# A change to a kernel

A Trainium2 kernel in raw Bass. Each change is traced through the code before it is run; then its result is given, and at the end why.

## The inputs

From the reference program:

~~~python
kernel_name = 'mk_recurrent_d1_jaxref_r8_cbadb0'
_drawn_inputs = setup_inputs
def setup_inputs(seed: int=0):
    np.random.seed(seed)
    _w = jnp.asarray
    def _L0_attn_setup():
        import jax, jax.numpy as jnp
        import numpy as np
        import math
        D_MODEL = 128
        D_QUERY = 64
        key = jax.random.key(seed)
        k1, k2, k3, k4 = jax.random.split(key, 4)
        X = jax.random.normal(k1, (4, 512, D_MODEL), dtype=jnp.float32)
        Wq = jax.random.normal(k2, (D_MODEL, D_QUERY), dtype=jnp.float32) * (1.0 / math.sqrt(D_MODEL))
        Wk = jax.random.normal(k3, (D_MODEL, D_QUERY), dtype=jnp.float32) * (1.0 / math.sqrt(D_MODEL))
        Wv = jax.random.normal(k4, (D_MODEL, D_MODEL), dtype=jnp.float32) * (1.0 / math.sqrt(D_MODEL))
        return {'X': X, 'Wq': Wq, 'Wk': Wk, 'Wv': Wv}
    _L0_attn_in = _L0_attn_setup()
    def _L0_ffn_setup():
        import jax, jax.numpy as jnp
        import numpy as np
        D = 128
        H = 512
        E = 8
        B, N = (2, 256)
        key = jax.random.key(seed)
        ks = jax.random.split(key, 5)
        x = jax.random.normal(ks[0], (B, N, D), dtype=jnp.float32)
        W1 = jax.random.normal(ks[1], (E, D, H), dtype=jnp.float32) / np.sqrt(D)
        W2 = jax.random.normal(ks[2], (E, H, D), dtype=jnp.float32) / np.sqrt(H)
        Wg = jax.random.normal(ks[3], (D, E), dtype=jnp.float32) / np.sqrt(D)
        bg = jax.random.normal(ks[4], (E,), dtype=jnp.float32) * 0.01
        return {'x': x, 'W1': W1, 'W2': W2, 'Wg': Wg, 'bg': bg}
    _L0_ffn_in = _L0_ffn_setup()
    _d = {'L0_attn_X': _L0_attn_in['X'], 'L0_attn_Wq': _L0_attn_in['Wq'], 'L0_attn_Wk': _L0_attn_in['Wk'], 'L0_attn_Wv': _L0_attn_in['Wv'], 'L0_ffn_W1': _L0_ffn_in['W1'], 'L0_ffn_W2': _L0_ffn_in['W2'], 'L0_ffn_Wg': _L0_ffn_in['Wg'], 'L0_ffn_bg': _L0_ffn_in['bg']}
    _x0 = _d['L0_attn_X']
    _d['L0_attn_X'] = jax.random.normal(jax.random.fold_in(jax.random.key(seed), 1), (32, 256, 128), dtype=_x0.dtype)
    del _x0
    return _d
def setup_inputs(seed=0):
    import zlib
    import numpy as np
    out = dict(_drawn_inputs(seed))
    spreads = {}
    factors = {'L0_ffn_bg': 6.415}
    for name, (base, spread) in spreads.items():
        noise = np.random.default_rng([zlib.crc32(name.encode()), seed]).standard_normal(out[name].shape)
        drawn = base * np.exp(spread * noise) if base else spread * noise
        out[name] = jnp.asarray(drawn.astype(out[name].dtype))
    for name, factor in factors.items():
        out[name] = (out[name] * factor).astype(out[name].dtype)
    return out
~~~

## The kernel

This version passes the check below. Parts that the changes do not touch are left out, as marked.

~~~python
from contextlib import ExitStack
import concourse.bass as bass
from concourse import mybir
P = 128
ALU = mybir.AluOpType
ACT = mybir.ActivationFunctionType
F32 = mybir.dt.float32
F16 = mybir.dt.float16
I32 = mybir.dt.int32
AX = mybir.AxisListType
EPS = 1e-5
BIG = 3.0e38
XN_SCALE = 1024.0
W_TOP = 16384.0
def pipeline(eng, count, unroll, warm, stages):
    last = count + max(lag for lag, _ in stages)
    lo = -(-warm // unroll) * unroll
    turns = max(0, (count - lo) // unroll)
    hi = lo + turns * unroll
    def peeled(s):
        for lag, step in stages:
            k = s - lag
            if 0 <= k < count:
                step(k, k // unroll, k % unroll, k)
    for s in range(min(lo, last) if turns else last):
        peeled(s)
    if turns:
        with eng.Fori(0, turns) as t:
            for j in range(unroll):
                for lag, step in stages:
                    k = lo + j - lag
                    step(t * unroll + k, t + k // unroll, k % unroll, k)
        for s in range(hi, last):
            peeled(s)
def routed_block(nc, X, Wq, Wk, Wv, W1, W2, Wg, bg, out):
    B, T, D = X.shape
    DQ = Wq.shape[1]
    E, _, H = W1.shape
    TOKENS = B * T
    NT = TOKENS // P
    TB = T // P
    GROUP = 4
    NG = NT // GROUP
    HC = H // P
    SLOTS = NT + E
    PAIRS = NT // 2 + E - 1
    VOID = 1 << TOKENS.bit_length()
    NPAD = SLOTS - NT
    ROW = 3 * D + 1
    VW = D + E
# ... lines 51 to 56 left out
    buf = nc.dram_tensor("sorted_rows", (SLOTS * P, ROW), F32, kind="Internal").ap()
    ctx = ExitStack()
    with ctx:
        def sb(name, shape, dt=F32):
            return ctx.enter_context(nc.sbuf_tensor(name, shape, dt))
        def sem(name):
            return ctx.enter_context(nc.semaphore(name))
# ... lines 64 to 66 left out
        v_all = sb("v_all", [P, NT * VW])
        w1_all = sb("w1_all", [P, E * H])
        w1_hi = [sb(f"w1_hi{c}", [P, E * P], F16) for c in range(HC)]
        w1_lo = [sb(f"w1_lo{c}", [P, E * P], F16) for c in range(HC)]
# ... lines 71 to 79 left out
        mask = sb("mask", [P, 2 * P])
# ... lines 81 to 85 left out
        rstd_all = sb("rstd_all", [P, NT])
        shift_all = sb("shift_all", [P, NT])
# ... lines 88 to 92 left out
        def in_work(*shape):
            size = 1
            for n in shape:
                size *= n
            view = work[:, taken[0]:taken[0] + size]
            taken[0] += size
            if len(shape) == 2:
                return view.rearrange("p (a b) -> p a b", a=shape[0])
            return view
# ... lines 102 to 108 left out
        before = sb("before", [P, E])
# ... lines 110 to 121 left out
        ids = sb("ids", [P, NT, 2], I32)
# ... lines 123 to 141 left out
        w_sum = sb("w_sum", [P, HC])
# ... lines 143 to 146 left out
        h_scale = sb("h_scale", [P, 1])
        RB = 4
        y_sb = sb("y_sb", [P, 2, T])
        masked = in_work(2, 3 * P)
        neg_max = sb("neg_max", [P, 2, TB])
        probs = xnT_ring[:, :, 0:3 * P]
        prob_sum = sb("prob_sum", [P, 4, TB])
        inv_sum = sb("inv_sum", [P, 2, TB])
        probsT = sb("probsT", [P, 2, 3 * P])
        rows = in_work(RB * TB, ROW + 1)
        RC = 8
        tile_in = x_all[:, 0:RC * 2 * ROW].rearrange("p (s h r) -> p s h r", s=RC, h=2)
        xs_hi = sb("xs_hi", [P, 2, 2 * P], F16)
# ... lines 160 to 167 left out
        bank = [ctx.enter_context(nc.psum_tensor(f"bank{i}", [P, 512], F32)) for i in range(8)]
        w_loaded = sem("w_loaded")
        w1_loaded = sem("w1_loaded")
# ... lines 171 to 184 left out
        shift_ready = sem("shift_ready")
        xnT_done = sem("xnT_done")
        xnT_ready = sem("xnT_ready")
        xnT_stored = sem("xnT_stored")
        v_done = sem("v_done")
        v_ready = sem("v_ready")
        route_step = sem("route_step")
        counts_in = sem("counts_in")
        counts_done = sem("counts_done")
        w_summed_up = sem("w_summed_up")
        places_ready = sem("places_ready")
        experts_ready = sem("experts_ready")
        pair_rows_ready = sem("pair_rows_ready")
        voids_ready = sem("voids_ready")
        pads_ready = sem("pads_ready")
        w_summed = sem("w_summed")
        scale_ready = sem("scale_ready")
# ... lines 202 to 205 left out
        scores_done = sem("scores_done")
        masked_ready = sem("masked_ready")
        probs_ready = sem("probs_ready")
        probsT_done = sem("probsT_done")
        probsT_ready = sem("probsT_ready")
        att_done = sem("att_done")
        inv_ready = sem("inv_ready")
        row_x = [sem(f"row_x{i}") for i in range(RB)]
        row_xn = sem("row_xn")
        row_ids = sem("row_ids")
        row_att = sem("row_att")
        row_sent = [sem(f"row_sent{i}") for i in range(RB)]
        pads_sent = sem("pads_sent")
        in_loaded = [sem(f"in_loaded{i}") for i in range(RC)]
        xsT_done = sem("xsT_done")
        xs_hi_ready = sem("xs_hi_ready")
# ... lines 222 to 230 left out
        out_sent = [sem(f"out_sent{i}") for i in range(RC)]
        def steady(eng, *waits):
            counts = [n if isinstance(n, int) else eng.to_reg(n) for _, n in waits]
            eng.wait_ge(consts_ready, 3)
            for (s, _), n in zip(waits, counts):
                eng.wait_ge(s, n)
        block = ctx.enter_context(nc.Block())
        @block.sync
        def _(sp):
            def load_x(g, turn, slot, least):
                if least >= 4:
                    sp.wait_ge(x_loaded[slot], 16 * turn)
                sp.dma_start(x_all[:, bass.ds(g * (GROUP * D), GROUP * D)],
                             x_tiles[:, bass.ds(g * GROUP, GROUP), :]).then_inc(x_loaded[slot], 16)
            def load_row_x(i, turn, slot, least):
                if least >= RB:
                    sp.wait_ge(row_sent[slot], 16 * TB * turn)
                sp.dma_start(rows[:, slot * TB:(slot + 1) * TB, 0:D],
                             x_tiles[:, bass.ds(i * TB, TB), :]).then_inc(row_x[slot], 16)
            def load_pair(k, turn, slot, least):
                if least >= RC:
                    sp.wait_ge(out_sent[slot], 32 * turn)
                row = nc.values_load(pair_row_i[0:1, bass.ds(k, 1)], engines=[sp.engine], min_val=0,
                                     max_val=(SLOTS - 2) * P,
                                     skip_runtime_bounds_check_because="at most the last pair's row")
                sp.dma_start(tile_in[:, slot, :, :],
                             buf[bass.ds(row, 2 * P), :].rearrange("(h p) r -> p h r", p=P)
                             ).then_inc(in_loaded[slot], 16)
            def load_rest(g, turn, slot, least):
                if least >= 2:
                    load_x(g, turn, slot, least)
            for g in range(2):
                load_x(g, 0, g, 0)
            sp.dma_start(wvg[:, 0:D], Wv).then_inc(w_loaded, 16)
            sp.dma_start(wvg[:, D:VW], Wg).then_inc(w_loaded, 16)
            sp.dma_start(wq_sb[:, :], Wq).then_inc(w_loaded, 16)
            sp.dma_start(wk_sb[:, :], Wk).then_inc(w_loaded, 16)
            sp.dma_start(bg_sb[:, :], bg_row.partition_broadcast(P)).then_inc(w_loaded, 16)
            pipeline(sp, NG, 4, 4, [(0, load_rest)])
            sp.dma_start(w1_all[:, :].rearrange("p (e h) -> p e h", e=E), w1_dram).then_inc(w1_loaded, 16)
            for i in range(RB):
                load_row_x(i, 0, i, i)
            for c in range(HC):
                sp.dma_start(w2_sb[c][:, :].rearrange("p (e d) -> p e d", d=D),
                             w2_dram[:, :, c, :]).then_inc(w2_loaded, 16)
            pipeline(sp, B - RB, RB, 0, [(0, lambda i, turn, slot, least: load_row_x(
                i + RB, turn + 1, slot, least + RB))])
            sp.wait_ge(pads_sent, 16 * NPAD)
            for slot in range(RB):
                sp.wait_ge(row_sent[slot], 16 * TB * (B // RB))
            sp.wait_ge(pair_rows_ready, 1)
            pipeline(sp, PAIRS, RC, RC, [(0, load_pair)])
            for slot in range(RC):
                sp.wait_ge(out_sent[slot], 32 * len(range(slot, PAIRS, RC)))
        @block.gpsimd
        def _(pool):
            pool.memset(neg_half[:, :], -0.5)
            pool.memset(ones[:, :], 1.0)
            pool.memset(ident[:, :], 0.0).then_inc(const_step, 1)
            pool.memset(mask[:, :], 0.0).then_inc(const_step, 1)
            pool.memset(below[:, :], 1.0).then_inc(const_step, 1)
            pool.wait_ge(const_step, 3)
# ... lines 293 to 296 left out
            pool.affine_select(out=below[:, :], in_=below[:, :], compare_op=ALU.is_gt, fill=0.0,
                               base=0, pattern=[[1, P]], channel_multiplier=-1).then_inc(consts_ready, 1)
            pool.iota(ids[:, :, 0], pattern=[[P, NT]], base=0, channel_multiplier=1).then_inc(consts_ready, 1)
            pool.memset(zeros[:, :], 0.0)
            pool.memset(pad_row[:, 0:3 * D], 0.0)
# ... lines 302 to 306 left out
            pool.iota(pair_no[:, :], pattern=[[1, PAIRS + 2]], base=-1, channel_multiplier=0,
                      allow_small_or_imprecise_dtypes=True).then_inc(consts_ready, 1)
            def rstd_of(g, turn, slot, least):
                steady(pool, (moments_ready, g + 1))
                pool.tensor_scalar(var_eps[:, slot, :], moments[:, slot, :, 1], EPS, None,
                                   ALU.add).then_inc(eps_added, 1)
                pool.wait_ge(eps_added, g + 1)
                pool.tensor_tensor(rstd[:, slot, :], var_eps[:, slot, :], neg_half[:, :],
# ... lines 315 to 317 left out
                pool.tensor_scalar(neg_rstd[:, slot, :], rstd[:, slot, :], -1.0, None,
                                   ALU.mult).then_inc(negated, 1)
                pool.wait_ge(negated, g + 1)
                pool.tensor_tensor(shift_all[:, bass.ds(g * GROUP, GROUP)], moments[:, slot, :, 0],
                                   neg_rstd[:, slot, :], ALU.mult).then_inc(shift_ready, 1)
            pool.wait_ge(consts_ready, 3)
            pipeline(pool, NG, 4, 4, [(0, rstd_of)])
            pool.wait_ge(pads_ready, 1)
            for m in range(NPAD):
                pool.indirect_dma_start(out=buf[:, :], in_=pad_row[:, :], in_offset=None,
                                        out_offset=bass.IndirectOffsetOnAxis(ap=pad_i[:, m:m + 1], axis=0),
                                        bounds_check=SLOTS * P - 1,
                                        oob_is_err=False).then_inc(pads_sent, 16)
            def send(i, turn, slot, least):
                steady(pool, (row_x[slot], 16 * (turn + 1)), (row_xn, i + 1), (row_ids, i + 1),
                       (row_att, i + 1))
                for h in range(TB):
                    r = rows[:, slot * TB + h, :]
                    pool.indirect_dma_start(
                        out=buf[:, :], in_=r[:, 0:ROW], in_offset=None,
                        out_offset=bass.IndirectOffsetOnAxis(ap=r[:, ROW:ROW + 1].bitcast(I32), axis=0),
                        bounds_check=SLOTS * P - 1, oob_is_err=False).then_inc(row_sent[slot], 16)
            pipeline(pool, B, RB, RB, [(0, send)])
            def send_out(k, turn, slot, least):
                steady(pool, (out_ready, k + 1), (ids_ready, k + 1))
                for h in range(2):
                    pool.indirect_dma_start(
                        out=out_rows, in_=tile_out[:, slot, h, :], in_offset=None,
                        out_offset=bass.IndirectOffsetOnAxis(ap=out_ids[:, slot, h:h + 1], axis=0),
                        bounds_check=TOKENS - 1, oob_is_err=False).then_inc(out_sent[slot], 16)
            pipeline(pool, PAIRS, RC, RC, [(0, send_out)])
        @block.scalar
        def _(act):
            act.wait_ge(wT_done, 2)
            act.copy(wqT[:, :], bank[7][0:DQ, 0:P]).then_inc(wT_copied, 1)
            act.copy(wkT[:, :], bank[7][0:DQ, P:2 * P]).then_inc(wT_copied, 1)
            act.wait_ge(a_done, 1)
            act.copy(a_sb[:, :], bank[7][:, 2 * P:3 * P]).then_inc(a_ready, 1)
            def xnT_out(g, turn, slot, least):
                act.wait_ge(xnT_done, g + 1)
                if least >= 2:
                    act.wait_ge(v_done, g - 1)
                act.copy(xnT_ring[:, slot % 2, :], bank[slot % 2][:, :]).then_inc(xnT_ready, 1)
                act.copy(xnT_all[:, bass.ds(g * (GROUP * P), GROUP * P)],
                         bank[slot % 2][:, :]).then_inc(xnT_stored, 1)
            def v_out(g, turn, slot, least):
                act.wait_ge(v_done, g + 1)
                for h in range(2):
                    last = act.copy(v_all[:, bass.ds(g * (GROUP * VW) + h * 2 * VW, 2 * VW)],
                                    bank[2 + 2 * (slot % 2) + h][:, 0:2 * VW])
                last.then_inc(v_ready, 1)
            pipeline(act, NG, 4, 4, [(0, xnT_out), (1, v_out)])
            act.wait_ge(w1_loaded, 16)
            for q in range(HC):
                last = act.activation(w1_lo[q][:, :], w1_all[:, q * E * P:(q + 1) * E * P], ACT.Abs,
                                      accum_out=w_sum[:, q:q + 1])
            last.then_inc(w_summed, 1)
            act.wait_ge(shift_ready, NG)
            def y_out(i, turn, slot, least):
                act.wait_ge(y_done, i + 1)
                if least >= 2:
                    act.wait_ge(scores_done, i - 1)
                act.copy(y_sb[:, slot % 2, :],
                         bank[6 + slot % 2][:, 0:T]).then_inc(y_ready, 1)
            def softmax(i, turn, slot, least):
                s = slot % 2
                act.wait_ge(masked_ready, i + 1)
                if least >= 2:
                    act.wait_ge(probsT_done, i - 1)
                if least >= 4:
                    act.wait_ge(inv_ready, i - 3)
                act.activation(probs[:, s, 0:P], masked[:, s, 0:P], ACT.Exp, bias=neg_max[:, s, 0:1],
                               scale=-1.0, accum_out=prob_sum[:, slot, 0:1])
                act.activation(probs[:, s, P:3 * P], masked[:, s, P:3 * P], ACT.Exp, bias=neg_max[:, s, 1:2],
                               scale=-1.0, accum_out=prob_sum[:, slot, 1:2]).then_inc(probs_ready, 1)
            def rest(i, turn, slot, least):
                if least >= RB:
                    act.wait_ge(row_sent[slot], 16 * TB * turn)
                act.wait_ge(row_x[slot], 16 * (turn + 1))
                for h in range(TB):
                    last = act.activation(rows[:, slot * TB + h, D:2 * D], rows[:, slot * TB + h, 0:D],
                                          ACT.Identity, bias=shift_all[:, bass.ds(i * TB + h, 1)],
                                          scale=rstd_all[:, bass.ds(i * TB + h, 1)])
                last.then_inc(row_xn, 1)
                if least == 0:
                    act.wait_ge(scale_ready, 1)
                act.activation(w1_hi[slot][:, bass.ds(turn * P, P)], w1_all[:, bass.ds(i * P, P)], ACT.Copy,
                               scale=w_scale[:, 0:1]).then_inc(hi_ready, 1)
            pipeline(act, B, 4, 8, [(0, y_out), (1, softmax), (2, rest)])
            def gelu(k, turn, slot, least):
                s = slot % 2
                if least >= 2:
                    act.wait_ge(down_done, k - 1)
                for q in range(2):
                    act.wait_ge(up_done, 2 * k + q + 1)
                    act.activation(hidden[:, s, 2 * q:2 * q + 2, :].rearrange("p c t -> p (c t)"),
                                   bank[2 * s + q][:, :], ACT.Gelu_apprx_tanh,
                                   scale=h_scale[:, 0:1]).then_inc(hidden_ready, 1)
            def tanh(k, turn, slot, least):
                s = slot % 2
                act.wait_ge(down_done, k + 1)
                if least >= 2:
                    act.wait_ge(gate_ready, k - 1)
                act.activation(tanh_y[:, s, :], bank[4 + s][:, 0:2 * D], ACT.Tanh,
                               scale=0.5).then_inc(tanh_ready, 1)
            pipeline(act, PAIRS, 4, 4, [(0, gelu), (1, tanh)])
        @block.vector
        def _(dve):
            def stats_of(g, turn, slot, least):
# ... lines 427 to 429 left out
                for j in range(GROUP):
                    last = dve.bn_stats(stats[:, slot % 2, j, :],
                                        x_all[:, bass.ds(g * (GROUP * D) + j * D, D)])
                last.then_inc(stats_done, 1)
                if least >= 4:
                    dve.wait_ge(xn_ready, g - 3)
                    dve.wait_ge(shift_ready, g - 3)
                steady(dve, (stats_done, g + 1))
                for j in range(GROUP):
                    last = dve.bn_aggr(moments[:, slot, j, :], stats[:, slot % 2, j, :])
                last.then_inc(moments_ready, 1)
            def normalise(g, turn, slot, least):
                dve.wait_ge(rstd_ready, g + 1)
                dve.wait_ge(moments_ready, g + 1)
                if least >= 2:
                    dve.wait_ge(xnT_done, g - 1)
                for j in range(GROUP):
                    last = dve.tensor_scalar(xn_ring[:, slot % 2, j * D:(j + 1) * D],
                                             x_all[:, bass.ds(g * (GROUP * D) + j * D, D)],
                                             moments[:, slot, j, 0:1], rstd[:, slot, j:j + 1],
                                             ALU.subtract, ALU.mult)
                last.then_inc(xn_ready, 1)
            dve.wait_ge(consts_ready, 3)
            pipeline(dve, NG, 4, 4, [(0, stats_of), (1, normalise)])
            steps = [0]
            def then(ins):
                steps[0] += 1
                ins.then_inc(route_step, 1)
                dve.wait_ge(route_step, steps[0])
            lg = logits.rearrange("p (n e) -> p n e", e=E)
            chosen_flat = chosen[:, :, :].rearrange("p e n -> p (e n)")
            running_flat = running[:, :, :].rearrange("p e n -> p (e n)")
            by_tile = chosen[:, :, :].rearrange("p e n -> p n e")
            run_by_tile = running[:, :, :].rearrange("p e n -> p n e")
            dve.wait_ge(v_ready, NG)
            dve.wait_ge(consts_ready, 5)
            dve.wait_ge(w_loaded, 80)
# ... lines 467 to 474 left out
                                   best[:, :, None].broadcast_to([P, NT, E]), ALU.is_equal))
            then(dve.tensor_tensor_scan(running_flat, zeros[:, :], chosen_flat, 0.0, ALU.add, ALU.add))
            dve.memset(before[:, 0:1], 0.0)
            then(dve.tensor_copy(before[:, 1:E], running[:, 0:E - 1, NT - 1]))
            then(dve.tensor_tensor(row_tot[:, :], running[:, :, NT - 1], before[:, :], ALU.subtract))
            dve.engine_nop().then_inc(counts_in, 1)
            dve.wait_ge(w_summed_up, 1)
            then(dve.tensor_reduce(w_top[:, :], bank[4][:, 0:P], AX.X, ALU.max))
            then(dve.tensor_scalar(w_top[:, :], w_top[:, :], 1e-30, None, ALU.max))
            then(dve.tensor_scalar(w_pow[:, :].bitcast(I32), w_top[:, :].bitcast(I32), 0x7F800000, None,
                                   ALU.bitwise_and))
            then(dve.reciprocal(w_recip[:, :], w_pow[:, :]))
            then(dve.tensor_scalar(h_scale[:, :], w_pow[:, :], 1.0 / (W_TOP * XN_SCALE), None, ALU.mult))
            dve.tensor_scalar(w_scale[:, :], w_recip[:, :], W_TOP, None, ALU.mult).then_inc(scale_ready, 1)
            dve.wait_ge(counts_done, 1)
            lower = bank[5][:, 0:E]
# ... lines 491 to 501 left out
            then(dve.tensor_reduce(pos_f[:, :], run_by_tile, AX.X, ALU.add))
            dve.tensor_copy(ids[:, :, 1], pos_f[:, :]).then_inc(places_ready, 1)
            then(dve.tensor_tensor_scan(cum_total[:, :], zeros[:, 0:E], total[:, :], 0.0, ALU.add, ALU.add))
            then(dve.tensor_tensor(cum_total[:, :], cum_total[:, :], total[:, :], ALU.subtract))
# ... lines 506 to 508 left out
            then(dve.tensor_tensor(pad_ge[:, :, :], pad_ge[:, :, :],
                                   total[:, None, :].broadcast_to([P, NPAD, E]), ALU.mult))
            then(dve.tensor_reduce(pad_f[:, :], pad_ge[:, :, :], AX.X, ALU.add))
            dve.tensor_tensor(pad_i[:, :], pad_f[:, :], pad_no[:, :], ALU.add).then_inc(pads_ready, 1)
            dve.wait_ge(scale_ready, 1)
            dve.wait_ge(places_ready, 1)
            def mask_max(i, turn, slot, least):
                s = slot % 2
                if least >= 2:
                    dve.wait_ge(probs_ready, i - 1)
                steady(dve, (scores_done, i + 1))
                dve.tensor_tensor_reduce(masked[:, s, 0:P], bank[s][:, 0:P], mask[:, P:2 * P],
                                         -(DQ ** -0.5), BIG, ALU.add, ALU.min, neg_max[:, s, 0:1])
                dve.tensor_tensor_reduce(masked[:, s, P:3 * P], bank[s][:, P:3 * P], mask[:, :],
                                         -(DQ ** -0.5), BIG, ALU.add, ALU.min,
                                         neg_max[:, s, 1:2]).then_inc(masked_ready, 1)
            def probsT_out(i, turn, slot, least):
                s = slot % 2
                dve.wait_ge(probsT_done, i + 1)
                if least >= 2:
                    dve.wait_ge(att_done, i - 1)
                dve.tensor_copy(probsT[:, s, :], bank[2 + s][:, 0:3 * P]).then_inc(probsT_ready, 1)
            def att_out(i, turn, slot, least):
                s = slot % 2
                dve.wait_ge(probs_ready, i + 1)
                if least >= 2:
                    dve.wait_ge(row_att, i - 1)
                dve.reciprocal(inv_sum[:, s, :], prob_sum[:, slot, :]).then_inc(inv_ready, 1)
                dve.wait_ge(hi_ready, i + 1)
                dve.scalar_tensor_tensor(w1_lo[slot][:, bass.ds(turn * P, P)], w1_all[:, bass.ds(i * P, P)],
                                         w_scale[:, 0:1], w1_hi[slot][:, bass.ds(turn * P, P)], ALU.mult,
                                         ALU.subtract).then_inc(w_split, 1)
                if least >= RB:
                    dve.wait_ge(row_sent[slot], 16 * TB * turn)
                r = rows[:, slot * TB:(slot + 1) * TB, :]
                dve.tensor_copy(r[:, :, 3 * D:3 * D + 2].bitcast(I32),
                                ids[:, bass.ds(i * TB, TB), :]).then_inc(row_ids, 1)
                dve.wait_ge(att_done, i + 1)
                dve.wait_ge(inv_ready, i + 1)
                dve.tensor_tensor(r[:, :, 2 * D:3 * D],
                                  bank[4 + s][:, 0:T].rearrange("p (n d) -> p n d", d=D),
                                  inv_sum[:, s, :, None].broadcast_to([P, TB, D]),
                                  ALU.mult).then_inc(row_att, 1)
            pipeline(dve, B, 4, 8, [(0, mask_max), (1, probsT_out), (2, att_out)])
            then(dve.tensor_scalar(pairs_i[:, :], tiles_i[:, :], 1, None, ALU.add))
            then(dve.tensor_scalar(pairs_i[:, :], pairs_i[:, :], 1, None, ALU.arith_shift_right))
            then(dve.tensor_copy(pairs[:, :], pairs_i[:, :]))
            then(dve.tensor_tensor_scan(pairs_end[:, :], zeros[:, 0:E], pairs[:, :], 0.0, ALU.add, ALU.add))
            then(dve.scalar_tensor_tensor(odd[:, :], pairs[:, :], 2.0, tiles[:, :], ALU.mult, ALU.subtract))
            then(dve.tensor_tensor(pair_ge[:, :, :], pair_no[:, :, None].broadcast_to([P, PAIRS + 2, E]),
# ... lines 559 to 561 left out
            dve.scalar_tensor_tensor(experts_i[:, :], expert[:, 1:PAIRS + 2], float(E),
                                     expert[:, 0:PAIRS + 1], ALU.mult, ALU.add).then_inc(experts_ready, 1)
            then(dve.tensor_tensor(pair_ge[:, :, :], pair_ge[:, :, :],
                                   odd[:, None, :].broadcast_to([P, PAIRS + 2, E]), ALU.mult))
# ... lines 566 to 580 left out
            dve.tensor_scalar(void_i[:, :, :].rearrange("p m h -> p h m"), tile_expert[:, :, :],
                              float(VOID), None, ALU.mult).then_inc(voids_ready, 1)
            def split_xs(k, turn, slot, least):
                s = slot % 2
# ... lines 585 to 587 left out
                xsT = bank[6 + s][:, 0:2 * P]
                dve.tensor_scalar(xs_hi[:, s, :], xsT, XN_SCALE, None, ALU.mult).then_inc(xs_hi_ready, 1)
                if least >= RC:
                    dve.wait_ge(out_sent[slot], 32 * turn)
# ... lines 592 to 598 left out
            def combine(k, turn, slot, least):
# ... lines 600 to 603 left out
                dve.scalar_tensor_tensor(y_gate[:, s, :], tanh_y[:, s, :], 1.0,
                                         bank[4 + s][:, 0:2 * D], ALU.add,
                                         ALU.mult).then_inc(gate_ready, 1)
                dve.wait_ge(gate_ready, k + 1)
                if least >= 2:
# ... lines 609 to 622 left out
        def _(pe):
# ... lines 624 to 629 left out
            def xnT_of(g, turn, slot, least):
                pe.wait_ge(xn_ready, g + 1)
                if least >= 2:
                    pe.wait_ge(xnT_stored, g - 1)
                for j in range(GROUP):
                    last = pe.transpose(bank[slot % 2][:, j * P:(j + 1) * P],
                                        xn_ring[:, slot % 2, j * D:(j + 1) * D], ident[:, :])
                last.then_inc(xnT_done, 1)
            def v_of(g, turn, slot, least):
                pe.wait_ge(xnT_ready, g + 1)
                if least >= 2:
                    pe.wait_ge(v_ready, g - 1)
                for j in range(GROUP):
                    b = bank[2 + 2 * (slot % 2) + j // 2]
                    last = pe.matmul(b[:, (j % 2) * VW:(j % 2 + 1) * VW],
                                     xnT_ring[:, slot % 2, j * P:(j + 1) * P], wvg[:, :],
                                     start=True, stop=True)
                last.then_inc(v_done, 1)
            pipeline(pe, NG, 4, 4, [(0, xnT_of), (1, v_of)])
            pe.wait_ge(a_ready, 1)
            pe.wait_ge(v_ready, NG)
            pe.wait_ge(xnT_stored, NG)
            def route():
                pe.wait_ge(w_summed, 1)
                for q in range(HC):
                    last = pe.matmul(bank[4][:, 0:P], w_sum[:, q:q + 1].broadcast_to([P, P]), ident[:, :],
                                     start=(q == 0), stop=(q == HC - 1))
                last.then_inc(w_summed_up, 1)
                pe.wait_ge(counts_in, 1)
                pe.matmul(bank[5][:, 0:E], below[:, :], row_tot[:, :], start=True, stop=True)
                pe.matmul(bank[5][:, E:2 * E], ones[:, :], row_tot[:, :], start=True,
                          stop=True).then_inc(counts_done, 1)
            def y_of(i, turn, slot, least):
                if least >= 2:
                    pe.wait_ge(y_ready, i - 1)
                pe.matmul(bank[6 + slot % 2][:, 0:T], a_sb[:, :],
                          xnT_all[:, bass.ds(i * T, T)], start=True, stop=True).then_inc(y_done, 1)
            def scores_of(i, turn, slot, least):
                s = slot % 2
                pe.wait_ge(y_ready, i + 1)
                if least >= 2:
                    pe.wait_ge(masked_ready, i - 1)
                pe.matmul(bank[s][:, 0:P], y_sb[:, s, 0:P], xnT_all[:, bass.ds(i * T, P)],
                          start=True, stop=True)
                pe.matmul(bank[s][:, P:3 * P], y_sb[:, s, P:2 * P], xnT_all[:, bass.ds(i * T, T)],
                          start=True, stop=True).then_inc(scores_done, 1)
            def probsT_of(i, turn, slot, least):
                s = slot % 2
                if least == 0:
                    route()
                pe.wait_ge(probs_ready, i + 1)
                if least >= 2:
                    pe.wait_ge(probsT_ready, i - 1)
                for j in range(3):
                    last = pe.transpose(bank[2 + s][:, j * P:(j + 1) * P], probs[:, s, j * P:(j + 1) * P],
                                        ident[:, :])
                last.then_inc(probsT_done, 1)
            def att_of(i, turn, slot, least):
                s = slot % 2
                pe.wait_ge(probsT_ready, i + 1)
                if least >= 2:
                    pe.wait_ge(row_att, i - 1)
                o = bank[4 + s][:, 0:T]
                v0, v1 = (v_all[:, bass.ds(i * (TB * VW) + h * VW, D)] for h in range(TB))
                pe.matmul(o[:, 0:D], probsT[:, s, 0:P], v0, start=True, stop=True)
                pe.matmul(o[:, D:2 * D], probsT[:, s, P:2 * P], v0, start=True, stop=False)
                pe.matmul(o[:, D:2 * D], probsT[:, s, 2 * P:3 * P], v1, start=False,
                          stop=True).then_inc(att_done, 1)
            pipeline(pe, B, 4, 8, [(0, y_of), (1, scores_of), (2, probsT_of), (3, att_of)])
            pe.wait_ge(experts_ready, 1)
            pe.wait_ge(w_split, B)
            pe.wait_ge(w2_loaded, 16 * HC)
            def xsT_of(k, turn, slot, least):
                s = slot % 2
                pe.wait_ge(in_loaded[slot], 16 * (turn + 1))
                if least >= 2:
                    pe.wait_ge(xs_lo_ready, k - 1)
                for h in range(2):
                    last = pe.transpose(bank[6 + s][:, h * P:(h + 1) * P], tile_in[:, slot, h, D:2 * D],
                                        ident[:, :])
                last.then_inc(xsT_done, 1)
            experts = [None]
            def load_experts(k, turn, slot, least):
                experts[0] = nc.values_load(experts_i[0:1, bass.ds(k, 1)], engines=[pe.engine], min_val=0,
                                            max_val=E * E - 1,
                                            skip_runtime_bounds_check_because="each expert is at most E - 1")
            def up(k, turn, slot, least):
# ... lines 717 to 721 left out
                for c in range(HC):
# ... lines 723 to 728 left out
                    if c % 2:
                        last.then_inc(up_done, 1)
            def down(k, turn, slot, least):
                if least == PAIRS - 1:
# ... lines 733 to 738 left out
                for h in range(2):
                    for c in range(HC):
                        last = pe.matmul(bank[4 + s][:, h * D:(h + 1) * D],
                                         hidden[:, s, c, h * P:(h + 1) * P],
                                         w2_sb[c][:, bass.ds(own, D)], start=(c == 0), stop=(c == HC - 1))
                last.then_inc(down_done, 1)
            pipeline(pe, PAIRS, RC, 4, [(1, load_experts), (0, xsT_of), (1, up), (2, down)])
_INS = ['L0_attn_X', 'L0_attn_Wq', 'L0_attn_Wk', 'L0_attn_Wv', 'L0_ffn_W1', 'L0_ffn_W2', 'L0_ffn_Wg', 'L0_ffn_bg']
_OUT = ((32, 256, 128), 'float32')
def kernel(**inputs):
# ... lines 749 to 754 left out
    for name in _INS:
        a = _np.ascontiguousarray(inputs[name])
        arrays[f"in_{name}_dram"] = a
        args.append(nc.dram_tensor(f"in_{name}_dram", a.shape, _mybir.dt.from_np(a.dtype), kind="ExternalInput").ap())
    shape, dtype = _OUT
    args.append(nc.dram_tensor("out_dram", shape, _mybir.dt.from_np(_np.dtype(dtype)), kind="ExternalOutput").ap())
# ... lines 761 to 764 left out
~~~

## The check

Each version is built for the chip and then run in the instruction-level simulator with its race detector on. The run must end, and the outputs must be finite and agree with the reference within bounds. A version can fail by a data race, a semaphore race, a deadlock, NaN or inf, wrong values, a read of memory that it has not written, or a refusal by the build. The simulator fills memory that was never written with NaN and refuses most reads of bytes that still belong to an earlier tile.

## Change 1, to the kernel above

~~~diff
--- before.py
+++ after.py
@@ -150,7 +150,6 @@
         masked = in_work(2, 3 * P)
         neg_max = sb("neg_max", [P, 2, TB])
         probs = xnT_ring[:, :, 0:3 * P]
-        prob_sum = sb("prob_sum", [P, 4, TB])
         inv_sum = sb("inv_sum", [P, 2, TB])
         probsT = sb("probsT", [P, 2, 3 * P])
         rows = in_work(RB * TB, ROW + 1)
@@ -190,6 +189,7 @@
         v_ready = sem("v_ready")
         route_step = sem("route_step")
         counts_in = sem("counts_in")
+        ones_set = sem("ones_set")
         counts_done = sem("counts_done")
         w_summed_up = sem("w_summed_up")
         places_ready = sem("places_ready")
@@ -212,7 +212,6 @@
         inv_ready = sem("inv_ready")
         row_x = [sem(f"row_x{i}") for i in range(RB)]
         row_xn = sem("row_xn")
-        row_ids = sem("row_ids")
         row_att = sem("row_att")
         row_sent = [sem(f"row_sent{i}") for i in range(RB)]
         pads_sent = sem("pads_sent")
@@ -247,6 +246,9 @@
                     sp.wait_ge(row_sent[slot], 16 * TB * turn)
                 sp.dma_start(rows[:, slot * TB:(slot + 1) * TB, 0:D],
                              x_tiles[:, bass.ds(i * TB, TB), :]).then_inc(row_x[slot], 16)
+            def load_row_x_rest(i, turn, slot, least):
+                if least >= RB:
+                    load_row_x(i, turn, slot, least)
             def load_pair(k, turn, slot, least):
                 if least >= RC:
                     sp.wait_ge(out_sent[slot], 32 * turn)
@@ -273,8 +275,7 @@
             for c in range(HC):
                 sp.dma_start(w2_sb[c][:, :].rearrange("p (e d) -> p e d", d=D),
                              w2_dram[:, :, c, :]).then_inc(w2_loaded, 16)
-            pipeline(sp, B - RB, RB, 0, [(0, lambda i, turn, slot, least: load_row_x(
-                i + RB, turn + 1, slot, least + RB))])
+            pipeline(sp, B, RB, RB, [(0, load_row_x_rest)])
             sp.wait_ge(pads_sent, 16 * NPAD)
             for slot in range(RB):
                 sp.wait_ge(row_sent[slot], 16 * TB * (B // RB))
@@ -329,8 +330,7 @@
                                         bounds_check=SLOTS * P - 1,
                                         oob_is_err=False).then_inc(pads_sent, 16)
             def send(i, turn, slot, least):
-                steady(pool, (row_x[slot], 16 * (turn + 1)), (row_xn, i + 1), (row_ids, i + 1),
-                       (row_att, i + 1))
+                steady(pool, (row_x[slot], 16 * (turn + 1)), (row_xn, i + 1), (row_att, i + 1))
                 for h in range(TB):
                     r = rows[:, slot * TB + h, :]
                     pool.indirect_dma_start(
@@ -367,43 +367,40 @@
                                     bank[2 + 2 * (slot % 2) + h][:, 0:2 * VW])
                 last.then_inc(v_ready, 1)
             pipeline(act, NG, 4, 4, [(0, xnT_out), (1, v_out)])
-            act.wait_ge(w1_loaded, 16)
-            for q in range(HC):
-                last = act.activation(w1_lo[q][:, :], w1_all[:, q * E * P:(q + 1) * E * P], ACT.Abs,
-                                      accum_out=w_sum[:, q:q + 1])
-            last.then_inc(w_summed, 1)
-            act.wait_ge(shift_ready, NG)
             def y_out(i, turn, slot, least):
                 act.wait_ge(y_done, i + 1)
                 if least >= 2:
                     act.wait_ge(scores_done, i - 1)
                 act.copy(y_sb[:, slot % 2, :],
                          bank[6 + slot % 2][:, 0:T]).then_inc(y_ready, 1)
+            def sum_w1():
+                act.wait_ge(w1_loaded, 16)
+                for q in range(HC):
+                    last = act.activation(w1_lo[q][:, :], w1_all[:, q * E * P:(q + 1) * E * P], ACT.Abs,
+                                          accum_out=w_sum[:, q:q + 1])
+                last.then_inc(w_summed, 1)
             def softmax(i, turn, slot, least):
                 s = slot % 2
+                if least == 0:
+                    sum_w1()
                 act.wait_ge(masked_ready, i + 1)
                 if least >= 2:
                     act.wait_ge(probsT_done, i - 1)
-                if least >= 4:
-                    act.wait_ge(inv_ready, i - 3)
                 act.activation(probs[:, s, 0:P], masked[:, s, 0:P], ACT.Exp, bias=neg_max[:, s, 0:1],
-                               scale=-1.0, accum_out=prob_sum[:, slot, 0:1])
+                               scale=-1.0)
                 act.activation(probs[:, s, P:3 * P], masked[:, s, P:3 * P], ACT.Exp, bias=neg_max[:, s, 1:2],
-                               scale=-1.0, accum_out=prob_sum[:, slot, 1:2]).then_inc(probs_ready, 1)
-            def rest(i, turn, slot, least):
-                if least >= RB:
-                    act.wait_ge(row_sent[slot], 16 * TB * turn)
-                act.wait_ge(row_x[slot], 16 * (turn + 1))
-                for h in range(TB):
-                    last = act.activation(rows[:, slot * TB + h, D:2 * D], rows[:, slot * TB + h, 0:D],
-                                          ACT.Identity, bias=shift_all[:, bass.ds(i * TB + h, 1)],
-                                          scale=rstd_all[:, bass.ds(i * TB + h, 1)])
-                last.then_inc(row_xn, 1)
+                               scale=-1.0).then_inc(probs_ready, 1)
+            def probsT_out(i, turn, slot, least):
+                s = slot % 2
+                act.wait_ge(probsT_done, i + 1)
+                if least >= 2:
+                    act.wait_ge(att_done, i - 1)
+                act.copy(probsT[:, s, :], bank[2 + s][:, 0:3 * P]).then_inc(probsT_ready, 1)
                 if least == 0:
                     act.wait_ge(scale_ready, 1)
                 act.activation(w1_hi[slot][:, bass.ds(turn * P, P)], w1_all[:, bass.ds(i * P, P)], ACT.Copy,
                                scale=w_scale[:, 0:1]).then_inc(hi_ready, 1)
-            pipeline(act, B, 4, 8, [(0, y_out), (1, softmax), (2, rest)])
+            pipeline(act, B, 4, 8, [(0, y_out), (1, softmax), (2, probsT_out)])
             def gelu(k, turn, slot, least):
                 s = slot % 2
                 if least >= 2:
@@ -451,6 +448,16 @@
                 last.then_inc(xn_ready, 1)
             dve.wait_ge(consts_ready, 3)
             pipeline(dve, NG, 4, 4, [(0, stats_of), (1, normalise)])
+            def mask_max(i, turn, slot, least):
+                s = slot % 2
+                if least >= 2:
+                    dve.wait_ge(probs_ready, i - 1)
+                steady(dve, (scores_done, i + 1))
+                dve.tensor_tensor_reduce(masked[:, s, 0:P], bank[s][:, 0:P], mask[:, P:2 * P],
+                                         -(DQ ** -0.5), BIG, ALU.add, ALU.min, neg_max[:, s, 0:1])
+                dve.tensor_tensor_reduce(masked[:, s, P:3 * P], bank[s][:, P:3 * P], mask[:, :],
+                                         -(DQ ** -0.5), BIG, ALU.add, ALU.min,
+                                         neg_max[:, s, 1:2]).then_inc(masked_ready, 1)
             steps = [0]
             def then(ins):
                 steps[0] += 1
@@ -478,6 +485,9 @@
             then(dve.tensor_copy(before[:, 1:E], running[:, 0:E - 1, NT - 1]))
             then(dve.tensor_tensor(row_tot[:, :], running[:, :, NT - 1], before[:, :], ALU.subtract))
             dve.engine_nop().then_inc(counts_in, 1)
+            dve.memset(v_all[:, :].rearrange("p (n v) -> p n v", v=VW)[:, :, D:D + 1], 1.0).then_inc(ones_set, 1)
+            for i in range(2):
+                mask_max(i, 0, i, i)
             dve.wait_ge(w_summed_up, 1)
             then(dve.tensor_reduce(w_top[:, :], bank[4][:, 0:P], AX.X, ALU.max))
             then(dve.tensor_scalar(w_top[:, :], w_top[:, :], 1e-30, None, ALU.max))
@@ -512,44 +522,35 @@
             dve.tensor_tensor(pad_i[:, :], pad_f[:, :], pad_no[:, :], ALU.add).then_inc(pads_ready, 1)
             dve.wait_ge(scale_ready, 1)
             dve.wait_ge(places_ready, 1)
-            def mask_max(i, turn, slot, least):
-                s = slot % 2
-                if least >= 2:
-                    dve.wait_ge(probs_ready, i - 1)
-                steady(dve, (scores_done, i + 1))
-                dve.tensor_tensor_reduce(masked[:, s, 0:P], bank[s][:, 0:P], mask[:, P:2 * P],
-                                         -(DQ ** -0.5), BIG, ALU.add, ALU.min, neg_max[:, s, 0:1])
-                dve.tensor_tensor_reduce(masked[:, s, P:3 * P], bank[s][:, P:3 * P], mask[:, :],
-                                         -(DQ ** -0.5), BIG, ALU.add, ALU.min,
-                                         neg_max[:, s, 1:2]).then_inc(masked_ready, 1)
-            def probsT_out(i, turn, slot, least):
-                s = slot % 2
-                dve.wait_ge(probsT_done, i + 1)
-                if least >= 2:
-                    dve.wait_ge(att_done, i - 1)
-                dve.tensor_copy(probsT[:, s, :], bank[2 + s][:, 0:3 * P]).then_inc(probsT_ready, 1)
             def att_out(i, turn, slot, least):
                 s = slot % 2
-                dve.wait_ge(probs_ready, i + 1)
-                if least >= 2:
-                    dve.wait_ge(row_att, i - 1)
-                dve.reciprocal(inv_sum[:, s, :], prob_sum[:, slot, :]).then_inc(inv_ready, 1)
+                if least >= RB:
+                    dve.wait_ge(row_sent[slot], 16 * TB * turn)
+                dve.wait_ge(row_x[slot], 16 * (turn + 1))
+                r = rows[:, slot * TB:(slot + 1) * TB, :]
+                for h in range(TB):
+                    dve.tensor_scalar(r[:, h, D:2 * D], r[:, h, 0:D], rstd_all[:, bass.ds(i * TB + h, 1)],
+                                      shift_all[:, bass.ds(i * TB + h, 1)], ALU.mult, ALU.add)
+                dve.tensor_copy(r[:, :, 3 * D:3 * D + 2].bitcast(I32),
+                                ids[:, bass.ds(i * TB, TB), :]).then_inc(row_xn, 1)
                 dve.wait_ge(hi_ready, i + 1)
                 dve.scalar_tensor_tensor(w1_lo[slot][:, bass.ds(turn * P, P)], w1_all[:, bass.ds(i * P, P)],
                                          w_scale[:, 0:1], w1_hi[slot][:, bass.ds(turn * P, P)], ALU.mult,
                                          ALU.subtract).then_inc(w_split, 1)
-                if least >= RB:
-                    dve.wait_ge(row_sent[slot], 16 * TB * turn)
-                r = rows[:, slot * TB:(slot + 1) * TB, :]
-                dve.tensor_copy(r[:, :, 3 * D:3 * D + 2].bitcast(I32),
-                                ids[:, bass.ds(i * TB, TB), :]).then_inc(row_ids, 1)
                 dve.wait_ge(att_done, i + 1)
+                att = bank[4 + s][:, 0:TB * (D + 1)].rearrange("p (n d) -> p n d", d=D + 1)
+                if least >= 2:
+                    dve.wait_ge(row_att, i - 1)
+                dve.reciprocal(inv_sum[:, s, :], att[:, :, D]).then_inc(inv_ready, 1)
                 dve.wait_ge(inv_ready, i + 1)
-                dve.tensor_tensor(r[:, :, 2 * D:3 * D],
-                                  bank[4 + s][:, 0:T].rearrange("p (n d) -> p n d", d=D),
+                dve.tensor_tensor(r[:, :, 2 * D:3 * D], att[:, :, 0:D],
                                   inv_sum[:, s, :, None].broadcast_to([P, TB, D]),
                                   ALU.mult).then_inc(row_att, 1)
-            pipeline(dve, B, 4, 8, [(0, mask_max), (1, probsT_out), (2, att_out)])
+            def mask_max_rest(i, turn, slot, least):
+                if least >= 2:
+                    mask_max(i, turn, slot, least)
+            dve.wait_ge(shift_ready, NG)
+            pipeline(dve, B, 4, 8, [(0, mask_max_rest), (2, att_out)])
             then(dve.tensor_scalar(pairs_i[:, :], tiles_i[:, :], 1, None, ALU.add))
             then(dve.tensor_scalar(pairs_i[:, :], pairs_i[:, :], 1, None, ALU.arith_shift_right))
             then(dve.tensor_copy(pairs[:, :], pairs_i[:, :]))
@@ -687,13 +688,17 @@
             def att_of(i, turn, slot, least):
                 s = slot % 2
                 pe.wait_ge(probsT_ready, i + 1)
+                if least == 0:
+                    pe.wait_ge(ones_set, 1)
+                    pe.wait_ge(scale_ready, 1)
+                    pe.wait_ge(places_ready, 1)
                 if least >= 2:
                     pe.wait_ge(row_att, i - 1)
-                o = bank[4 + s][:, 0:T]
-                v0, v1 = (v_all[:, bass.ds(i * (TB * VW) + h * VW, D)] for h in range(TB))
-                pe.matmul(o[:, 0:D], probsT[:, s, 0:P], v0, start=True, stop=True)
-                pe.matmul(o[:, D:2 * D], probsT[:, s, P:2 * P], v0, start=True, stop=False)
-                pe.matmul(o[:, D:2 * D], probsT[:, s, 2 * P:3 * P], v1, start=False,
+                o = bank[4 + s]
+                v0, v1 = (v_all[:, bass.ds(i * (TB * VW) + h * VW, D + 1)] for h in range(TB))
+                pe.matmul(o[:, 0:D + 1], probsT[:, s, 0:P], v0, start=True, stop=True)
+                pe.matmul(o[:, D + 1:2 * D + 2], probsT[:, s, P:2 * P], v0, start=True, stop=False)
+                pe.matmul(o[:, D + 1:2 * D + 2], probsT[:, s, 2 * P:3 * P], v1, start=False,
                           stop=True).then_inc(att_done, 1)
             pipeline(pe, B, 4, 8, [(0, y_of), (1, scores_of), (2, probsT_of), (3, att_of)])
             pe.wait_ge(experts_ready, 1)
~~~

### Trace

1. The hunks, in diff order.
 - SBUF: `prob_sum` is removed.
 - Semaphores: `ones_set` is added and `row_ids` removed.
 - SP: `load_row_x_rest` replaces the shifted lambda; it touches `rows`, `row_x`, `row_sent`.
 - Pool: `send` drops its `row_ids` wait.
 - ACT: the W1 sum moves into `softmax` at `least == 0`. The Exp calls lose `accum_out`. `rest` is gone, `probsT_out` moves in from DVE, and the `shift_ready` and `inv_ready` waits go.
 - DVE: `mask_max` is defined earlier. A memset writes column D of every `v_all` tile. `mask_max` 0 and 1 run before routing finishes.
 - DVE: `att_out` now writes xn and ids and takes sums from PSUM. The pipeline becomes `(0, mask_max_rest), (2, att_out)`.
 - PE: `att_of` gains three waits and uses 129 columns per half in banks 4 and 5.

2. SP trips. B=32, RB=4, `pipeline(sp, B, RB, RB, ...)`: lo=4, turns=7, hi=32. Peeled k=0..3 have least<4 and do nothing. In the loop, j=0, t=0 gives i=4, turn 1, slot 0 and waits `row_sent[0] >= 32`, the two sends of tile 0. The last is i=31, turn 7, slot 3, wait 224. These are the lambda's values, so the change is equivalent.

3. `send` without `row_ids`. The id write is now `dve.tensor_copy(r[:, :, 3 * D:3 * D + 2]...).then_inc(row_xn, 1)`, preceded on the same queue by two `tensor_scalar` into D:2D. Could `row_xn` announce only the copy? The send also waits `(row_att, i + 1)`, incremented by an instruction several places later, behind waits on `hi_ready`, `att_done` and `inv_ready`. The Trainium skill's PSUM page calls the VectorE queue strict FIFO, and a Vector instruction starts after its predecessor's drain. The send is behind all four writes of the row.

4. Row normalisation on DVE. Old: Identity with scale=rstd, bias=shift. New: mult by `rstd_all`, add `shift_all`, both fp32 [P,1], which satisfies the equal-dtype rule for two pointer scalars. Who writes them? Pool; `shift_ready` reaches NG=16, and `dve.wait_ge(shift_ready, NG)` now stands before the DVE pipeline, the wait ACT used to make. The writer of `rstd_all` is in rstd_of, partly left out. `row_x[slot] >= 16*(turn+1)` covers the x columns; `row_sent` comes before the overwrite. ACT has no remaining reader of `shift_all`, so its lost wait is harmless.

5. The ones column. `v_all` has NT*VW = 64*136 columns, and the memset hits column 128 of each 136, the first gate logit. ACT wrote it; DVE earlier waited `v_ready >= NG`. The logits were taken from it in left-out lines, but `chosen`, which derives from them, is consumed by a scan under `then`, which waits for completion. The memset follows that. No printed line reads the gate columns later. PE's first read of column D waits `ones_set >= 1`, and PE had no earlier `v_all` read. Ordered both ways.

6. PSUM in `att_of`. Columns 0:129 are one start/stop group. Then 129:258 starts, and a third matmul accumulates with start=False. 258 fp32 is 1032 bytes, inside a 2 KiB bank. The second start clears the bank's written bits, but the first group is already finished and its data stays. The third adds on bits set by the second. Element D of each half is the sum of probsT over keys, the same sum `accum_out` gave. `v0` at i*272+h*136, width 129, stays in its tile; last i=31, h=1: 8568+129=8697 of 8704.

7. Banks 4 and 5 against routing. The old order came through DVE's `probsT_out`, after all routing. That order is lost. What replaces it? `scale_ready` follows `tensor_reduce(w_top, bank[4][:, 0:P])` through `then` waits. For bank 5, `places_ready` follows the position computation that uses `lower`. Does `total`, read by DVE after `places_ready`, still live in `bank[5][:, E:2*E]`? Lines 491-501 are left out. Bare names such as `lower` denote views, while `total[:, :]` and `total[:, None, :]` are written as the SBUF handles `row_tot[:, :]` and `pos_f[:, :]` are. Nothing printed makes it a PSUM view; this remains an unseen risk.

8. Startup waits. PE s=0: y0. s=1: y1, scores0. s=2: y2 (needs y_ready 1), scores1 (y_ready 2), then probsT0 with `route()`. ACT: y_out0, y_out1, then softmax0 does `sum_w1` and increments `w_summed` before it waits `masked_ready`. DVE increments `counts_in`, then mask_max 0 and 1 need scores_done 1 and 2, both issued by PE before `route()`. After that DVE waits `w_summed_up`, which needs only `w_summed`. Does ACT's `scale_ready` wait close a circle? ACT reaches it after probsT_done 1, which needs `counts_in` and probs_ready 1, both available; DVE reaches `scale_ready` with no further ACT output. No circle.

9. Middle trip, i=10. DVE mask_max(10) needs probs_ready 9 and scores_done 11, PE step 11. That needs y_ready 11 (start of ACT step 10) and masked_ready 9. DVE att_out(8) needs hi_ready 9 (end of ACT step 10) and att_done 9 (PE step 11). ACT step 10 needs softmax9: masked_ready 10, from DVE step 9; and probsT_done 9, PE step 10. PE step 11's att_of(8) needs probsT_ready 9, ACT step 10, and row_att 7, att_out(6) at DVE step 8. Every dependency points to an earlier step or an earlier place in the step.
 Last trips: DVE hi=32, peeled 32 and 33 give att_out 30 and 31. ACT peels the same; PE peels to 34.

10. Buffer reuse with two slots. ACT `probsT` write i waits att_done i-1, so matmuls i-2 are done. PE transposes into bank 2+s wait probsT_ready i-1, so ACT's read i-2 is over. `att_of` i waits row_att i-1, so both DVE reads of bank 4+s (reciprocal, product) of i-2 are complete. `inv_sum` is rewritten after row_att i-1; its read waits inv_ready i+1. `probs` and `masked` keep probsT_done and probs_ready. The removed `inv_ready` wait guarded only `prob_sum`, which no longer exists.

11. Early `masked` writes. `masked = in_work(2, 3 * P)` is now written while routing temporaries are alive. Can it share bytes with them? `in_work` advances `taken[0]` by `size`, and the printed lines show no reset. `rows`, taken next, is loaded by SP with no routing wait, so at least `rows` is separate from live routing data. The lines between are left out; no printed overlap exists. `mask` is ready: DVE passed consts_ready 5.

12. W1 split and later phase. `sum_w1` writes `w1_lo` as scratch on ACT; DVE writes `w1_lo` after `hi_ready`, a later ACT increment. `w_scale` is read after `scale_ready`. PE enters the expert phase after `experts_ready` and `w_split >= 32`; banks 2 and 3 were last read by ACT before probsT_ready 32, which att_of(31) waited for.

13. Legality. The reciprocal reads `att[:, :, D]` from PSUM, [P,2] with step 129 fp32, element-aligned. The product has one PSUM input, one SBUF input. ACT copies PSUM to SBUF. SBUF shrinks by `prob_sum`; semaphores net to zero. No use of `prob_sum` or `row_ids` remains in the printed lines.

14. Weighing: no printed step shows a fault. The riskiest new access is PE writing banks 4 and 5 while DVE is still in routing; `pe.wait_ge(scale_ready, 1)` and `pe.wait_ge(places_ready, 1)` close it, provided `total` is in SBUF as its indexing suggests. If that were otherwise, the failure would be a data race; if the `masked` placement were, a data race or wrong values. The forecast is a pass.

Verdict before the run: it passes the check (chance of passing: 82 in 100).

### Result

The version passed the check.

## Why change 1 passed

A near version failed with a data race:

~~~text
PsumBankConflict: PSUM bank conflict (core 0): PE WRITE(bank4) and the earlier DVE READ(bank4) both use PSUM bank 4, partitions 0-31, and nothing orders them: the earlier instruction is DVE instruction #213 and engine PE is only synchronized with DVE instructions through #212.
Prior Instruction I-1818 : DVE TensorReduce wait:S[w_summed_up]>=1 out=[dt.float32@w_top_set:[[1, 128], [1, 1]]] in=[dt.float32@bank4_set:[[512, 128], [1, 128]]] op=AluOpType.max axis=AxisListType.X  update:S[route_step]++1
[cut]
~~~

From that version to this one:

~~~diff
--- before.py
+++ after.py
@@ -247,4 +247,7 @@
                 sp.dma_start(rows[:, slot * TB:(slot + 1) * TB, 0:D],
                              x_tiles[:, bass.ds(i * TB, TB), :]).then_inc(row_x[slot], 16)
+            def load_row_x_rest(i, turn, slot, least):
+                if least >= RB:
+                    load_row_x(i, turn, slot, least)
             def load_pair(k, turn, slot, least):
                 if least >= RC:
@@ -273,6 +276,5 @@
                 sp.dma_start(w2_sb[c][:, :].rearrange("p (e d) -> p e d", d=D),
                              w2_dram[:, :, c, :]).then_inc(w2_loaded, 16)
-            pipeline(sp, B - RB, RB, 0, [(0, lambda i, turn, slot, least: load_row_x(
-                i + RB, turn + 1, slot, least + RB))])
+            pipeline(sp, B, RB, RB, [(0, load_row_x_rest)])
             sp.wait_ge(pads_sent, 16 * NPAD)
             for slot in range(RB):
@@ -689,4 +691,6 @@
                 if least == 0:
                     pe.wait_ge(ones_set, 1)
+                    pe.wait_ge(scale_ready, 1)
+                    pe.wait_ge(places_ready, 1)
                 if least >= 2:
                     pe.wait_ge(row_att, i - 1)
~~~

The place most likely to break is PE's first `att_of`. In the starting kernel, `probsT_ready` came from DVE's `probsT_out`, issued after DVE's waits on `scale_ready` and `places_ready`, so attention's first writes to banks 4 and 5 came after routing's reads. Change 1 moves `probsT_out` to ACT, which increments `probsT_ready` before its own `act.wait_ge(scale_ready, 1)`. That order is gone.

The near version had only `pe.wait_ge(ones_set, 1)` there. Its message reports a PE write of bank 4 against DVE #213, the reduce waiting on `w_summed_up` that reads bank 4 into `w_top`, with PE synchronized only through #212. The cut message does not name the writer. It is likely the first matmul of `att_of(0)`.

This version adds `pe.wait_ge(scale_ready, 1)`, incremented after that reduce has completed under `then`, and `pe.wait_ge(places_ready, 1)` for `lower` in bank 5. The SP hunks between the two versions only restate the same trips.

The message supplies the deciding rule: two engines' accesses to one bank and the same partitions must be ordered. The Trainium skill's PSUM page likewise asks for guarding by bank and quadrant. The new waits make no circle: `route()` is issued before `att_of(0)`, and routing needs nothing from it.

On a chip. No chip run of this version is shown, and a pass in the simulator leaves that open.

The trace in hindsight. Step 7 decided it, naming the lost order and both waits that replace it.

Step 9 is false in "Every dependency points to an earlier step": its own trip has DVE step 10 needing PE step 11. There is still no circle, since that PE step needs ACT step 10 and DVE step 8.

Step 3 is false in "a Vector instruction starts after its predecessor's drain": the VectorE page says an instruction that is not held starts earlier and that the drain is no visibility fence.

Step 8 never tested the new PE waits for a circle; the run ended.

Steps 7 and 11 rested on left-out lines for `total` and `masked`. The run reported no conflict on either, which settles them for the check only.

To carry over. When a handoff moves from one engine to another, list what the old engine had finished before signalling, and check that the consumer still waits for each such read of a PSUM bank it is about to write.
